# A change to a kernel

A Trainium2 kernel in raw Bass for eight cores. Each change is traced through the code before it is run; then its result is given, and at the end why.

## The inputs

From the reference program:

~~~python
kernel_name = 'mk_macaron_d1_jaxref_1024_4806f2'
def setup_inputs(seed: int = 0):
    np.random.seed(seed)
    _w = jnp.asarray
    def _L0_attn_setup():
        import jax, jax.numpy as jnp
        import numpy as np
        DIM = 1024
        NUM_HEADS = 16
        HEAD_DIM = DIM // NUM_HEADS
        EPS = 1e-06
        def _xavier(key, shape, gain=0.1):
            fan_in, fan_out = (shape[1], shape[0])
            limit = gain * np.sqrt(6.0 / (fan_in + fan_out))
            return jax.random.uniform(key, shape, jnp.float32, -limit, limit)
        def _phi(x):
            return jax.nn.elu(x) + 1.0
        key = jax.random.key(seed)
        kx, kq, kk, kv, ko = jax.random.split(key, 5)
        B, N = (4, 4096)
        return {'x': jax.random.normal(kx, (B, N, DIM), jnp.float32), 'Wq': _xavier(kq, (DIM, DIM)), 'bq': jnp.zeros((DIM,), jnp.float32), 'Wk': _xavier(kk, (DIM, DIM)), 'bk': jnp.zeros((DIM,), jnp.float32), 'Wv': _xavier(kv, (DIM, DIM)), 'bv': jnp.zeros((DIM,), jnp.float32), 'Wo': _xavier(ko, (DIM, DIM)), 'bo': jnp.zeros((DIM,), jnp.float32)}
    _L0_attn_in = _L0_attn_setup()
    def _L0_ffn_setup():
        import jax, jax.numpy as jnp
        import numpy as np
        key = jax.random.key(seed)
        kx, kw = jax.random.split(key)
        x = jax.random.normal(kx, (32, 4096, 1024), dtype=jnp.float32)
        weight = jax.random.normal(kw, (1024, 1024), dtype=jnp.float32) * 0.01
        return {'x': x, 'weight': weight}
    _L0_ffn_in = _L0_ffn_setup()
    _d = {
        "L0_attn_x": _L0_attn_in["x"],
        "L0_attn_Wq": _L0_attn_in["Wq"],
        "L0_attn_bq": _L0_attn_in["bq"],
        "L0_attn_Wk": _L0_attn_in["Wk"],
        "L0_attn_bk": _L0_attn_in["bk"],
        "L0_attn_Wv": _L0_attn_in["Wv"],
        "L0_attn_bv": _L0_attn_in["bv"],
        "L0_attn_Wo": _L0_attn_in["Wo"],
        "L0_attn_bo": _L0_attn_in["bo"],
        "L0_ffn_weight": _L0_ffn_in["weight"],
    }
    _x0 = _d["L0_attn_x"]
    _d["L0_attn_x"] = jax.random.normal(jax.random.fold_in(jax.random.key(seed), 1), (32, 2048, 1024), dtype=_x0.dtype)
    del _x0
    return _d
~~~

## The kernel

This version passes the check below.

~~~python
import numpy as np
from contextlib import ExitStack
import concourse.bass as bass
import concourse.mybir as mybir
from concourse.bass_utils import run_bass_kernel_spmd
F32 = mybir.dt.float32
BF16 = mybir.dt.bfloat16
AF = mybir.ActivationFunctionType
ALU = mybir.AluOpType
NCORE = 8
SEQ_PER_CORE = 4
SEQ_LEN = 2048
D = 1024
P = 128
NJ = SEQ_LEN // P
NT = SEQ_PER_CORE * NJ
HD = 64
LN_EPS = 1e-5
ATT_EPS = 1e-6
NX = 4
NY = 3
NXY = NX + NY
NA = 6
LF = 2
LX = LF + 1
LQ = 2
LN = NJ + 1
LA = LN + 4
LO = LA + 2
YALL = NT - 19
NEND = NT + LQ - LN
NS = 8
HEADS = ((0, 2), (3, 1))
def xbuf(t):
    return t if t < NS else (t - NS) % NX
def xuse(t):
    return 1 if t < NS else (t - NS) // NX + 1 + (xbuf(t) < NS)
def ybuf(t):
    return NX + t % NY if t < YALL else (t - YALL) % NXY
def yuse(t):
    return sum(ybuf(j) == ybuf(t) for j in range(t + 1))
def upto(n):
    return min(max(n, 0), NT)
def build_nc():
    nc = bass.Bass("TRN2", target_bir_lowering=False)
    x = nc.dram_tensor("x", [SEQ_PER_CORE, SEQ_LEN, D], F32, kind="ExternalInput").ap()
    wqT = nc.dram_tensor("wqT", [D, D], F32, kind="ExternalInput").ap()
    wkT = nc.dram_tensor("wkT", [D, D], F32, kind="ExternalInput").ap()
    wvT = nc.dram_tensor("wvT", [D, D], F32, kind="ExternalInput").ap()
    woT = nc.dram_tensor("woT", [D, D], F32, kind="ExternalInput").ap()
    wfT = nc.dram_tensor("wfT", [D, D], F32, kind="ExternalInput").ap()
    bqc = nc.dram_tensor("bqc", [P, 8], F32, kind="ExternalInput").ap()
    bk = nc.dram_tensor("bk", [1, D], F32, kind="ExternalInput").ap()
    bvh = nc.dram_tensor("bvh", [2, D // 2], F32, kind="ExternalInput").ap()
    bo = nc.dram_tensor("bo", [1, D], F32, kind="ExternalInput").ap()
    out = nc.dram_tensor("out", [SEQ_PER_CORE, SEQ_LEN, D], F32, kind="ExternalOutput").ap()
    y1scr = nc.dram_tensor("y1scr", [NT, P, D], F32, kind="Internal").ap()
    def tok(ap3, t):
        return ap3[t // NJ, (t % NJ) * P:(t % NJ + 1) * P, :]
    es = ExitStack()
    with es:
        sb = lambda name, shape, dt: es.enter_context(nc.sbuf_tensor(name, shape, dt))
        sem = lambda name: es.enter_context(nc.semaphore(name))
        sw = sb("sw", [P, 8, D], BF16)
        wk = sb("wk", [P, 8, D], BF16)
        wv = sb("wv", [P, 8, D], BF16)
        wq = sb("wq", [P, 8, D], BF16)
        wo = sb("wo", [P, 8, D], BF16)
        xy = sb("xy", [P, NXY, D], F32)
        u0 = sb("u0", [P, D], BF16)
        u0fm = sb("u0fm", [P, 8, P], BF16)
        u1 = sb("u1", [P, D], BF16)
        u1fm = sb("u1fm", [P, 2, 4, 8, P], BF16)
        kb = sb("kb", [P, D], BF16)
        ek = sb("ek", [P, D], BF16)
        vb = sb("vb", [P, 2 * 8, 66], BF16)
        att = sb("att", [P, NA, 8, 512], BF16)
        stg = att[:, 0:4, :, :].rearrange("p g a b -> p (g a b)").bitcast(F32).rearrange("p (s n) -> p s n", n=D)
        flat2 = lambda ap: ap.rearrange("p a b -> p (a b)")
        x7 = flat2(att[:, 3, 0:4, :]).bitcast(F32)
        xb = lambda t: x7 if t == NXY else xy[:, xbuf(t), :]
        phk = lambda z: flat2(att[:, 4 + z // 4, 2 * (z % 4):2 * (z % 4) + 2, :]) if z < NS else ek[:, :]
        u1b = lambda f: flat2(att[:, 2, 2 * (f % 4):2 * (f % 4) + 2, :]) if f < NS else u1[:, :]
        rd = sb("rd", [P, 2, 512], F32)
        bz = rd[:, 0, :].rearrange("p (c e) -> p c e", e=HD)
        u2 = sb("u2", [P, D], BF16)
        u2fm = sb("u2fm", [P, 2, 8, P], BF16)
        u0b = lambda a: ek[:, :] if a < NS and a % 2 else u0[:, :]
        u0f = lambda f: u2fm[:, f % 2, :, :] if f < NS else u0fm[:, :, :]
        kbb = lambda i: u2[:, :] if i < NS and i % 2 else kb[:, :]
        ident = sb("ident", [P, P], BF16)
        kvz = sb("kvz", [P, 8, HD], BF16)
        zrep = sb("zrep", [P, 8, HD], BF16)
        bk1 = sb("bk1", [P, D], F32)
        bvb = sb("bvb", [P, 8, HD], F32)
        bob = sb("bob", [P, D], F32)
        bqs = sb("bqs", [P, 8], F32)
        bq1 = sb("bq1", [P, 8], F32)
        epsc = sb("epsc", [P, 1], F32)
        epsa = sb("epsa", [P, 1], F32)
        neg1 = sb("neg1", [P, 1], F32)
        st = sb("st", [P, 3, 2, 6], F32)
        mv1 = sb("mv1", [P, NS, 2], F32)
        mv2 = sb("mv2", [P, 2, 2], F32)
        mv3 = sb("mv3", [P, 2, 2], F32)
        ln1 = sb("ln1", [P, NS, 1], F32)
        ln2 = sb("ln2", [P, 2, 1], F32)
        ln3 = sb("ln3", [P, 2, 1], F32)
        rs1 = sb("rs1", [P, NS, 1], F32)
        nm1 = sb("nm1", [P, NS, 1], F32)
        rs2 = sb("rs2", [P, 2, 1], F32)
        rs3 = sb("rs3", [P, 2, 1], F32)
        nm3 = sb("nm3", [P, 2, 1], F32)
        pA = es.enter_context(nc.psum_tensor("pA", [P, 2, 512], F32))
        pB = es.enter_context(nc.psum_tensor("pB", [P, 2, 512], F32))
        pC = es.enter_context(nc.psum_tensor("pC", [P, 2, 512], F32))
        pKV = es.enter_context(nc.psum_tensor("pKV", [P, 2, 512], F32))
        pKv = pKV[:, :, 0:264].rearrange("p b (c e) -> p b c e", e=66)
        pT = pKV[:, :, :].bitcast(BF16).rearrange("p b (c n) -> p b c n", n=P)
        fps = lambda f: pB if f < NS and f % 2 else pA
        kps = lambda i: pC if i < NS and i % 2 == 0 else pB
        flat = lambda ps: ps[:, :, :].rearrange("p b n -> p (b n)")
        gMem, gBk, gBq, gBias = sem("gMem"), sem("gBk"), sem("gBq"), sem("gBias")
        gWq, gWk, gWv, gWo = sem("gWq"), sem("gWk"), sem("gWv"), sem("gWo")
        gStg = [sem(f"gStg{b}") for b in range(8)]
        sSw = sem("sSw")
        vNm1, sU0, sT0, sT1, tT0, tT1 = [sem(n) for n in ("vNm1", "sU0", "sT0", "sT1", "tT0", "tT1")]
        dX = [sem(f"dX{b}") for b in range(NS)]
        dU0T = sem("dU0T")
        dU1T = [sem(f"dU1T{b}") for b in range(8)]
        dU2T = [sem(f"dU2T{b}") for b in range(2)]
        dY1s = [sem(f"dY1s{b}") for b in range(NS)]
        dY1o = [sem(f"dY1o{b}") for b in range(NX)]
        dY1i = [sem(f"dY1i{b}") for b in range(NXY)]
        dOut = [sem(f"dOut{b}") for b in range(NXY)]
        vC, vBk, vMv1, vU0, vY1, vMv2, vU1 = [sem(n) for n in ("vC", "vBk", "vMv1", "vU0", "vY1", "vMv2", "vU1")]
        vBz, vKvz, vKb, vPhiK, vQ, vAt = [sem(n) for n in ("vBz", "vKvz", "vKb", "vPhiK", "vQ", "vAt")]
        vYb, vY2, vMv3, vNm, vY3 = [sem(n) for n in ("vYb", "vY2", "vMv3", "vNm", "vY3")]
        sC, sR1, sR2, sR3, sEK, sV, sEQ, sLd, sRd, sU2 = [
            sem(n) for n in ("sC", "sR1", "sR2", "sR3", "sEK", "sV", "sEQ", "sLd", "sRd", "sU2")]
        tF, tKV, tK, tV, tN, tQ, tA, tF2 = [sem(n) for n in ("tF", "tKV", "tK", "tV", "tN", "tQ", "tA", "tF2")]
        block = es.enter_context(nc.Block())
        SLOTS = range(NT + LO)
        def spilled(e, j):
            if j < NS:
                e.wait_ge(dY1s[j], 16)
            else:
                e.wait_ge(dY1o[xbuf(j)], 16 * ((j - NS) // NX + 1))
        @block.sync
        def _(e):
            def load_x(a):
                e.dma_start(out=xb(a), in_=tok(x, a)).then_inc(dX[xbuf(a)], 16)
            load_x(0)
            for c in range(8):
                e.dma_start(out=stg[:, c, :], in_=wfT[c * P:(c + 1) * P, :]).then_inc(gStg[c], 16)
                if c % 2:
                    if c < 7:
                        load_x((c + 1) // 2)
            for a in range(4, NS):
                if a == 7:
                    e.wait_ge(sSw, 8)
                load_x(a)
            e.wait_ge(gWv, 16)
            for f in range(NS):
                e.wait_ge(vY1, f + 1)
                e.dma_start(out=y1scr[f], in_=xb(f)).then_inc(dY1s[f], 16)
            for i in SLOTS:
                f = i + LF
                if NS <= f < NT:
                    e.wait_ge(vU1, f + 1)
                    e.wait_ge(tQ, 8 * (f // 4 - 1))
                    e.dma_start(out=u1fm[:, (f // 4) % 2, f % 4, :, :], in_=u1[:, :],
                                transpose=True).then_inc(dU1T[f % 8], 16)
                a = i + LX
                if NS <= a < NT:
                    e.wait_ge(vU0, a - NS + 1)
                    e.wait_ge(tF, a)
                    e.dma_start(out=u0fm[:, :, :], in_=u0[:, :], transpose=True).then_inc(dU0T, 16)
                if NS <= a + 2 < NT:
                    j = a + 2 - NX if a + 2 >= NS + NX else a + 2 - NS
                    e.wait_ge(vU1, j + 1)
                    spilled(e, j)
                    load_x(a + 2)
                o = i - LO
                if 0 <= o < NT:
                    e.wait_ge(vY3, o + 1)
                    e.dma_start(out=tok(out, o), in_=xy[:, ybuf(o), :]).then_inc(dOut[ybuf(o)], 16)
                t = i - LA
                if 0 <= t < NT:
                    e.wait_ge(sU2, t + 1)
                    if t >= 2:
                        e.wait_ge(tF2, t - 1)
                    e.dma_start(out=u2fm[:, t % 2, :, :], in_=u2[:, :],
                                transpose=True).then_inc(dU2T[t % 2], 16)
            e.wait_ge(vY3, NT)
            for b in range(NXY):
                e.wait_ge(dOut[b], 16 * sum(ybuf(t) == b for t in range(NT)))
        @block.gpsimd
        def _(e):
            e.memset(epsc[:, :], LN_EPS).then_inc(gMem, 1)
            e.memset(epsa[:, :], ATT_EPS).then_inc(gMem, 1)
            e.memset(neg1[:, :], -1.0).then_inc(gMem, 1)
            e.memset(vb[:, :, HD:66], 1.0).then_inc(gMem, 1)
            e.memset(ident[:, :], 1.0).then_inc(gMem, 1)
            e.wait_ge(gMem, 5)
            e.affine_select(out=ident[:, :], in_=ident[:, :], pattern=[[-1, P]], compare_op=ALU.is_equal,
                            fill=0.0, base=0, channel_multiplier=1).then_inc(gMem, 1)
            e.wait_ge(sSw, 6)
            e.dma_start(out=wk[:, :, :], in_=wkT.rearrange("(c p) d -> p c d", p=P)).then_inc(gWk, 16)
            e.dma_start(out=bk1[:, :], in_=bk[0:1, :].broadcast_to([P, D])).then_inc(gBk, 16)
            e.dma_start(out=wv[:, :, :], in_=wvT.rearrange("(c p) d -> p c d", p=P)).then_inc(gWv, 16)
            e.dma_start(out=bqs[:, :], in_=bqc[:, :]).then_inc(gBq, 16)
            e.dma_start(out=wq[:, :, :], in_=wqT.rearrange("(c p) d -> p c d", p=P)).then_inc(gWq, 16)
            for i in SLOTS:
                if i == 6:
                    e.dma_start(out=bvb[0:64, :, :].rearrange("p c e -> p (c e)"),
                                in_=bvh[0:1, :].broadcast_to([64, D // 2])).then_inc(gBias, 16)
                    e.dma_start(out=bvb[64:128, :, :].rearrange("p c e -> p (c e)"),
                                in_=bvh[1:2, :].broadcast_to([64, D // 2])).then_inc(gBias, 16)
                    e.dma_start(out=bob[:, :], in_=bo[0:1, :].broadcast_to([P, D])).then_inc(gBias, 16)
                f = i + LF
                if NS <= f < NT:
                    e.wait_ge(vY1, f + 1)
                    e.dma_start(out=y1scr[f], in_=xb(f)).then_inc(dY1o[xbuf(f)], 16)
                if 8 <= i < 16:
                    c = i - 8
                    for half, head in enumerate(HEADS[c % 2]):
                        head = 4 * (c // 2) + head
                        e.dma_start(out=wo[half * HD:(half + 1) * HD, c, :],
                                    in_=woT[head * HD:(head + 1) * HD, :]).then_inc(gWo, 16)
                t = i - LA + 1
                if 0 <= t < NT:
                    b = ybuf(t)
                    if yuse(t) >= 2:
                        e.wait_ge(dOut[b], 16 * (yuse(t) - 1))
                    else:
                        spilled(e, max(j for j in range(NT) if xbuf(j) == b))
                    spilled(e, t)
                    e.dma_start(out=xy[:, b, :], in_=y1scr[t]).then_inc(dY1i[b], 16)
        vn = [0]
        def vsync(v, ins):
            vn[0] += 1
            ins.then_inc(vC, 1)
            v.wait_ge(vC, vn[0])
        def bn_two(v, s, src):
            v.bn_stats(st[:, s, 0, :], src[:, 0:512])
            vsync(v, v.bn_stats(st[:, s, 1, :], src[:, 512:1024]))
        def aggr(v, s, mv):
            return v.bn_aggr(mv, st[:, s, :, :].rearrange("p a b -> p (a b)"))
        def phi_q(v, q, k):
            c = 2 * (q % 4) + k
            dst = att[:, (q // 4) % NA, c, :]
            v.wait_ge(sEQ, 2 * q + k + 1)
            vsync(v, v.tensor_scalar(dst, dst, 1.0, None, ALU.min))
            v.scalar_tensor_tensor(dst, pA[:, k, :], bq1[:, c:c + 1], dst, ALU.add, ALU.max).then_inc(vQ, 1)
        def phi_k(v, i):
            v.wait_ge(sEK, i + 1)
            vsync(v, v.tensor_scalar(phk(i), phk(i), 1.0, None, ALU.min))
            v.tensor_tensor(phk(i), phk(i), kbb(i), ALU.max).then_inc(vPhiK, 1)
        def mult_attn(v, n, k):
            num = (pB, pC)[k] if n < NEND else (pA, pKV)[k]
            v.wait_ge(sRd, 2 * n + k + 1)
            v.tensor_tensor(att[:, (n // 4) % NA, 2 * (n % 4) + k, :], num[:, 1, :], rd[:, k, :],
                            ALU.mult).then_inc(vAt, 1)
        def kv_state(v, s):
            v.wait_ge(tKV, NJ * (s + 1))
            if s == 0:
                v.wait_ge(gBias, 48)
            if s >= 1:
                v.wait_ge(tN, 2 * NJ * s)
                v.wait_ge(vAt, 2 * NJ * s)
            for b in range(2):
                c4 = slice(4 * b, 4 * b + 4)
                zb = pKv[:, b, :, HD:HD + 1].broadcast_to([P, 4, HD])
                v.tensor_tensor(bz[:, c4, :], bvb[:, c4, :], zb, ALU.mult).then_inc(vBz, 1)
                v.tensor_copy(zrep[:, c4, :], zb)
                v.wait_ge(vBz, 2 * s + b + 1)
                kv = v.tensor_tensor(kvz[:, c4, :], pKv[:, b, :, 0:HD], bz[:, c4, :], ALU.add)
            kv.then_inc(vKvz, 1)
        @block.vector
        def _(v):
            def norm0(a):
                v.wait_ge(sR1, a + 1)
                if a == NS:
                    v.wait_ge(tT0, NS)
                else:
                    v.wait_ge(dU0T, 16 * (a - NS))
                v.tensor_scalar(u0[:, :], xb(a), mv1[:, a % NS, 0:1], rs1[:, a % NS, :],
                                ALU.subtract, ALU.mult).then_inc(vU0, 1)
            def stats0(a):
                v.wait_ge(dX[xbuf(a)], 16 * xuse(a))
                bn_two(v, 0, xb(a))
                if a >= NS:
                    v.wait_ge(sR1, a - NS + 1)
                aggr(v, 0, mv1[:, a % NS, :]).then_inc(vMv1, 1)
            def neg_mean0(a):
                v.wait_ge(vMv1, a + 1)
                v.tensor_scalar(nm1[:, a, :], mv1[:, a, 0:1], -1.0, None, ALU.mult).then_inc(vNm1, 1)
            def stats1(f):
                v.wait_ge(vY1, f + 1)
                bn_two(v, 1, xb(f))
                if f >= 2:
                    v.wait_ge(sR2, f - 1)
                aggr(v, 1, mv2[:, f % 2, :]).then_inc(vMv2, 1)
            def resid1(f):
                v.wait_ge(tF, f + 1)
                v.scalar_tensor_tensor(xb(f), flat(fps(f)), 0.5, xb(f), ALU.mult, ALU.add).then_inc(vY1, 1)
            def norm1(f):
                v.wait_ge(sR2, f + 1)
                v.tensor_scalar(u1b(f), xb(f), mv2[:, f % 2, 0:1], rs2[:, f % 2, :],
                                ALU.subtract, ALU.mult).then_inc(vU1, 1)
            def k_half(i, h):
                v.wait_ge(tK, 2 * i + h + 1)
                if h == 0 and i >= 2:
                    v.wait_ge(vPhiK, i - 1 if i < NS else i)
                v.tensor_tensor(kbb(i)[:, h * 512:(h + 1) * 512], kps(i)[:, h, :],
                                bk1[:, h * 512:(h + 1) * 512], ALU.add).then_inc(vKb, 1)
            for a in range(4):
                stats0(a)
                neg_mean0(a)
            for f in range(NS):
                resid1(f)
                if f == 0:
                    v.wait_ge(sSw, 8)
                stats1(f)
                if f + 4 < NS:
                    stats0(f + 4)
                    neg_mean0(f + 4)
                if f >= 4:
                    v.wait_ge(tT1, f - 3)
                norm1(f)
            v.wait_ge(gBk, 16)
            v.tensor_scalar(bk1[:, :], bk1[:, :], 1.0, None, ALU.add).then_inc(vBk, 1)
            v.wait_ge(vBk, 1)
            for i in range(NS):
                if i == 1:
                    v.wait_ge(sU0, NS)
                for h in range(2):
                    k_half(i, h)
                if i >= 1:
                    phi_k(v, i - 1)
            phi_k(v, NS - 1)
            for i in SLOTS:
                a, f, n, q, z, t, o = i + LX, i + LF, i - LN, i - LQ, i - 1, i - LA, i - LO
                hasF, hasN, hasQ = 0 <= f < NT, 0 <= n < NT, 0 <= q < NT
                last = 0 <= z < NT and z % NJ == NJ - 1
                hasF = hasF and f >= NS
                if NS <= a < NT:
                    stats0(a)
                if hasN and hasF:
                    v.wait_ge(tN, 2 * n + 2)
                    mult_attn(v, n, 0)
                if hasF:
                    resid1(f)
                if hasN and hasF:
                    mult_attn(v, n, 1)
                if last and hasF:
                    kv_state(v, z // NJ)
                if hasF:
                    stats1(f)
                if NS <= i < NT:
                    k_half(i, 0)
                if hasF:
                    if f > NS:
                        v.wait_ge(dU1T[(f - 1) % 8], 16 * ((f - 1) // 8))
                    norm1(f)
                if NS <= i < NT:
                    k_half(i, 1)
                if NS <= a < NT:
                    norm0(a)
                if NS <= i < NT:
                    phi_k(v, i)
                if hasQ:
                    if q == 0:
                        v.wait_ge(gBq, 16)
                        vsync(v, v.tensor_scalar(bq1[:, :], bqs[:, :], 1.0, None, ALU.add))
                    phi_q(v, q, 0)
                if hasN and hasQ and not hasF:
                    v.wait_ge(tN, 2 * n + 2)
                    mult_attn(v, n, 0)
                    mult_attn(v, n, 1)
                if last and not hasF:
                    kv_state(v, z // NJ)
                if hasQ:
                    phi_q(v, q, 1)
                if 0 <= t < NT:
                    yb = xy[:, ybuf(t), :]
                    v.wait_ge(dY1i[ybuf(t)], 16 * yuse(t))
                    v.tensor_tensor(yb, yb, bob[:, :], ALU.add).then_inc(vYb, 1)
                    v.wait_ge(tA, t + 1)
                    v.wait_ge(vYb, t + 1)
                    v.tensor_tensor(yb, flat(pB), yb, ALU.add).then_inc(vY2, 1)
                if hasN and not hasQ:
                    v.wait_ge(tN, 2 * n + 2)
                    mult_attn(v, n, 0)
                    mult_attn(v, n, 1)
                if 0 <= t < NT:
                    v.wait_ge(vY2, t + 1)
                    bn_two(v, 2, yb)
                    if t >= 2:
                        v.wait_ge(sU2, t - 1)
                    aggr(v, 2, mv3[:, t % 2, :]).then_inc(vMv3, 1)
                    v.wait_ge(vMv3, t + 1)
                    v.tensor_scalar(nm3[:, t % 2, :], mv3[:, t % 2, 0:1], -1.0, None, ALU.mult).then_inc(vNm, 1)
                if 0 <= o < NT:
                    v.wait_ge(tF2, o + 1)
                    yb = xy[:, ybuf(o), :]
                    v.scalar_tensor_tensor(yb, flat(pC), 0.5, yb, ALU.mult, ALU.add).then_inc(vY3, 1)
        sn = [0]
        def rstd(e, var, tmp, dst, done):
            sn[0] += 1
            e.activation(tmp, var, AF.Ln, bias=epsc[:, :]).then_inc(sC, 1)
            e.wait_ge(sC, sn[0])
            e.activation(dst, tmp, AF.Exp, scale=-0.5).then_inc(done, 1)
        def rden(e, den, dst, k):
            e.activation(dst, den, AF.Ln, bias=epsa[:, :]).then_inc(sLd, 1)
            e.wait_ge(sLd, k)
            e.activation(dst, dst, AF.Exp, scale=-1.0).then_inc(sRd, 1)
        @block.scalar
        def _(e):
            def rstd1(a):
                e.wait_ge(vMv1, a + 1)
                if a >= 2 * NS:
                    e.wait_ge(vU0, a - 2 * NS + 1)
                rstd(e, mv1[:, a % NS, 1:2], ln1[:, a % NS, :], rs1[:, a % NS, :], sR1)
            def rstd2(f):
                e.wait_ge(vMv2, f + 1)
                if f >= 2:
                    e.wait_ge(vU1, f - 1)
                rstd(e, mv2[:, f % 2, 1:2], ln2[:, f % 2, :], rs2[:, f % 2, :], sR2)
            def norm0(a):
                rstd1(a)
                e.wait_ge(sR1, a + 1)
                e.wait_ge(vNm1, a + 1)
                sn[0] += 1
                e.activation(nm1[:, a, :], nm1[:, a, :], AF.Identity, scale=rs1[:, a, :]).then_inc(sC, 1)
                e.wait_ge(sC, sn[0])
                if a >= 2:
                    e.wait_ge(tT0, a - 1)
                e.activation(u0b(a), xb(a), AF.Identity, bias=nm1[:, a, :], scale=rs1[:, a, :]).then_inc(sU0, 1)
            def evict0(a):
                e.wait_ge(tT0, a + 1)
                if a >= 2:
                    e.wait_ge(tF, a - 1)
                e.copy(u0f(a), pT[:, 0, :, :]).then_inc(sT0, 1)
            def evict1(f):
                e.wait_ge(tT1, f + 1)
                e.copy(u1fm[:, f // 4, f % 4, :, :], pT[:, 1, :, :]).then_inc(sT1, 1)
            def sign(c):
                e.wait_ge(gStg[c], 16)
                e.sign(sw[:, c, :], stg[:, c, :]).then_inc(sSw, 1)
            def exp_k(i):
                e.wait_ge(vKb, 2 * i + 2)
                e.activation(phk(i), kbb(i), AF.Exp, bias=neg1[:, :]).then_inc(sEK, 1)
            def rdens(n):
                x_, y_ = (pB, pC) if n < NEND else (pA, pKV)
                e.wait_ge(tN, 2 * n + 1)
                if n >= 1:
                    e.wait_ge(vAt, 2 * n)
                rden(e, x_[:, 0, :], rd[:, 0, :], 2 * n + 1)
                rden(e, y_[:, 0, :], rd[:, 1, :], 2 * n + 2)
            e.wait_ge(gMem, 6)
            norm0(0)
            for c in range(0, 2):
                sign(c)
            evict0(0)
            norm0(1)
            for c in range(2, 4):
                sign(c)
            evict0(1)
            norm0(2)
            for c in range(4, 6):
                sign(c)
            norm0(3)
            for c in range(6, 8):
                sign(c)
            for f in range(NS):
                if f + 2 < NS:
                    evict0(f + 2)
                rstd2(f)
                if f + 4 < NS:
                    norm0(f + 4)
                if f >= 2:
                    evict1(f - 2)
            for i in range(NS):
                if i < 2:
                    evict1(NS - 2 + i)
                exp_k(i)
            for i in SLOTS:
                a, f, n, q, t = i + LX, i + LF, i - LN, i - LQ, i - LA
                hasF, hasN, hasQ = 0 <= f < NT, 0 <= n < NT, 0 <= q < NT
                hasF = hasF and f >= NS
                if hasN and not hasQ or hasN and hasF:
                    rdens(n)
                if NS <= a < NT:
                    rstd1(a)
                if hasF:
                    rstd2(f)
                if NS <= i < NT:
                    e.wait_ge(tKV, i)
                    exp_k(i)
                if q == 0:
                    e.wait_ge(gBq, 16)
                if hasQ and q % 4 == 0 and q // 4 >= NA:
                    e.wait_ge(tA, 4 * (q // 4 - NA + 1))
                for k in range(2):
                    if hasQ:
                        c = 2 * (q % 4) + k
                        e.wait_ge(tQ, 2 * q + k + 1)
                        e.activation(att[:, (q // 4) % NA, c, :], pA[:, k, :], AF.Exp,
                                     bias=bqs[:, c:c + 1]).then_inc(sEQ, 1)
                    if k == 0 and hasN and hasQ and not hasF:
                        rdens(n)
                if 0 <= i < NT:
                    if i >= 1:
                        e.wait_ge(tKV, i)
                    for h in range(2):
                        e.wait_ge(tV, 2 * i + h + 1)
                        e.copy(vb[:, 8 * h:8 * h + 8, 0:HD],
                               pC[:, h, :].rearrange("p (g e) -> p g e", e=HD)).then_inc(sV, 1)
                if 0 <= t < NT:
                    e.wait_ge(vMv3, t + 1)
                    rstd(e, mv3[:, t % 2, 1:2], ln3[:, t % 2, :], rs3[:, t % 2, :], sR3)
                    e.wait_ge(sR3, t + 1)
                    e.wait_ge(vNm, t + 1)
                    sn[0] += 1
                    e.activation(nm3[:, t % 2, :], nm3[:, t % 2, :], AF.Identity, scale=rs3[:, t % 2, :]).then_inc(sC, 1)
                    e.wait_ge(sC, sn[0])
                    if t >= 1:
                        e.wait_ge(dU2T[(t - 1) % 2], 16 * ((t - 1) // 2 + 1))
                    e.activation(u2[:, :], xy[:, ybuf(t), :], AF.Identity, bias=nm3[:, t % 2, :],
                                 scale=rs3[:, t % 2, :]).then_inc(sU2, 1)
        def proj_half(e, dst, lhs, w_sb, h):
            for c in range(8):
                mm = e.matmul(dst, lhs(c), w_sb[:, c, h * 512:(h + 1) * 512], start=(c == 0), stop=(c == 7))
            return mm
        @block.tensor
        def _(e):
            def den_num(i, kb_done):
                n, t, o = i - LN, i - LA, i - LO
                X, Y = (pB, pC) if n < NEND else (pA, pKV)
                e.wait_ge(vKvz, n // NJ + 1)
                e.wait_ge(vQ, 2 * n + 2 if n < NEND else 2 * NT)
                if n >= 1:
                    e.wait_ge(vAt, 2 * n)
                e.wait_ge(vKb, kb_done)
                e.wait_ge(sV, 2 * upto(i))
                if n < NEND:
                    if t >= 1:
                        e.wait_ge(vY2, upto(t))
                    if o >= 1:
                        e.wait_ge(vY3, upto(o))
                g, c = (n // 4) % NA, 2 * (n % 4)
                for bank, w in ((0, zrep), (1, kvz)):
                    e.matmul(X[0:HD, bank, :], w[0:HD, c, :], att[0:HD, g, c, :],
                             start=True, stop=True, tile_position=(0, 0))
                    e.matmul(Y[HD:P, bank, :], w[HD:P, c, :], att[HD:P, g, c, :],
                             start=True, stop=True, tile_position=(HD, HD))
                    e.matmul(X[HD:P, bank, :], w[0:HD, c + 1, :], att[0:HD, g, c + 1, :],
                             start=True, stop=True, tile_position=(0, HD))
                    e.matmul(Y[0:HD, bank, :], w[HD:P, c + 1, :], att[HD:P, g, c + 1, :],
                             start=True, stop=True, tile_position=(HD, 0)).then_inc(tN, 1)
            def ffn(f, i, hasN):
                e.wait_ge(vY1, f)
                if f < NS:
                    e.wait_ge(sT0, f + 1)
                else:
                    e.wait_ge(dU0T, 16 * (f - NS + 1))
                for h in range(2):
                    mm = proj_half(e, fps(f)[:, h, :], lambda c: u0f(f)[:, c, :], sw, h)
                    if h == 0 and hasN:
                        den_num(i, 2 * i)
                mm.then_inc(tF, 1)
            def transp0(a):
                e.wait_ge(sU0, a + 1)
                if a >= 1:
                    e.wait_ge(sT0, a)
                for c in range(8):
                    mm = e.transpose(pT[:, 0, c, :], u0b(a)[:, c * P:(c + 1) * P], ident[:, :])
                mm.then_inc(tT0, 1)
            def transp1(f):
                e.wait_ge(vU1, f + 1)
                if f >= 1:
                    e.wait_ge(sT1, f)
                for c in range(8):
                    mm = e.transpose(pT[:, 1, c, :], u1b(f)[:, c * P:(c + 1) * P], ident[:, :])
                mm.then_inc(tT1, 1)
            def kv_update(z):
                e.wait_ge(vPhiK, z + 1)
                e.wait_ge(sV, 2 * z + 2)
                if z == 0:
                    e.wait_ge(sT1, NS)
                elif z % NJ == 0:
                    e.wait_ge(vKvz, z // NJ)
                for hd in range(16):
                    r, c = HD * (hd % 2), hd // 2
                    mm = e.matmul(pKv[r:r + HD, c // 4, c % 4, :], phk(z)[:, hd * HD:(hd + 1) * HD], vb[:, hd, :],
                                  start=(z % NJ == 0 and c % 4 == 0), stop=(z % NJ == NJ - 1 and c % 4 == 3),
                                  tile_position=(0, r), skip_group_check=True)
                mm.then_inc(tKV, 1)
            def proj_k(i, h):
                proj_half(e, kps(i)[:, h, :], lambda c: u1fm[:, (i // 4) % 2, i % 4, c, :], wk, h).then_inc(tK, 1)
            e.wait_ge(gMem, 6)
            transp0(0)
            e.wait_ge(sT0, 1)
            for c in range(8):
                if c == 2:
                    transp0(1)
                e.wait_ge(sSw, c + 1)
                for h in range(2):
                    mm = e.matmul(pA[:, h, :], u0f(0)[:, c, :], sw[:, c, h * 512:(h + 1) * 512],
                                  start=(c == 0), stop=(c == 7))
            mm.then_inc(tF, 1)
            transp0(2)
            for f in range(1, NS):
                if f >= 2:
                    e.wait_ge(vY1, f - 1)
                e.wait_ge(sT0, f + 1)
                for h in range(2):
                    mm = proj_half(e, fps(f)[:, h, :], lambda c: u0f(f)[:, c, :], sw, h)
                mm.then_inc(tF, 1)
                if f + 2 < NS:
                    transp0(f + 2)
                if f >= 2:
                    transp1(f - 2)
            e.wait_ge(gWk, 16)
            for i in range(NS):
                e.wait_ge(sT1, i + 1)
                if i == 1:
                    e.wait_ge(vY1, NS)
                if i >= 2:
                    e.wait_ge(vKb, 2 * i - 2)
                for h in range(2):
                    proj_k(i, h)
                if i < 2:
                    transp1(NS - 2 + i)
            for i in SLOTS:
                f, n, q, t, o, z = i + LF, i - LN, i - LQ, i - LA, i - LO, i - 1
                hasF, hasN, hasQ = NS <= f < NT, 0 <= n < NT, 0 <= q < NT
                if hasN and not hasQ:
                    den_num(i, 2 * NT)
                if hasF:
                    if q >= 1:
                        e.wait_ge(vQ, 2 * q)
                    ffn(f, i, hasN)
                if 0 <= z < NT and f >= NS:
                    kv_update(z)
                if NS <= i < NT:
                    e.wait_ge(dU1T[i % 8], 16 * (i // 8))
                    e.wait_ge(vKb, 2 * i)
                    if t >= 1:
                        e.wait_ge(vY2, t)
                    nb = upto(n + 1) if hasF else upto(n)
                    for h in range(2):
                        if nb >= 1:
                            e.wait_ge((sLd, vAt)[h], 2 * nb - 1)
                        proj_k(i, h)
                if hasQ:
                    g = q // 4
                    e.wait_ge(vY1, max(NS, upto(f + 1)))
                    if q == 0:
                        e.wait_ge(gWq, 16)
                    if q >= 1:
                        e.wait_ge(vQ, 2 * q)
                    if q % 4 == 0:
                        for j in range(q, q + 4):
                            if j >= NS:
                                e.wait_ge(dU1T[j % 8], 16 * (j // 8))
                for k in range(2):
                    if hasQ:
                        c = 2 * (q % 4) + k
                        for kc in range(8):
                            mm = e.matmul(pA[:, k, :], wq[:, kc, c * P:(c + 1) * P], u1fm[:, g % 2, :, kc, :],
                                          start=(kc == 0), stop=(kc == 7))
                        mm.then_inc(tQ, 1)
                    if k == 0 and hasN and hasQ and not hasF:
                        den_num(i, 2 * upto(i + 1))
                if 0 <= z and f < NS:
                    kv_update(z)
                if 0 <= i < NT:
                    if i == 0:
                        e.wait_ge(gWv, 16)
                        e.wait_ge(vKb, 2 * NS)
                    if o >= 1:
                        e.wait_ge(vY3, o)
                    if i >= 1:
                        e.wait_ge(sV, 2 * i)
                    for h in range(2):
                        if n >= 0:
                            e.wait_ge((sLd, vAt)[h], 2 * n + 2)
                        proj_half(e, pC[:, h, :], lambda c: u1fm[:, (i // 4) % 2, i % 4, c, :], wv, h).then_inc(tV, 1)
                nd = min(n + 1, NEND)
                if 0 <= t < NT:
                    if t == 0:
                        e.wait_ge(gWo, 256)
                    e.wait_ge(vAt, 8 * (t // 4 + 1))
                    e.wait_ge(vKb, 2 * upto(i + 1))
                    if t >= 1:
                        e.wait_ge(vY2, t)
                    for h in range(2):
                        e.wait_ge((sLd, vAt)[h], 2 * nd - 1)
                        mm = proj_half(e, pB[:, h, :],
                                       lambda c: att[:, (t // 4) % NA, c, (t % 4) * P:(t % 4 + 1) * P], wo, h)
                    mm.then_inc(tA, 1)
                if 0 <= o < NT:
                    e.wait_ge(dU2T[o % 2], 16 * (o // 2 + 1))
                    e.wait_ge(sV, 2 * upto(i + 1))
                    if o >= 1:
                        e.wait_ge(vY3, o)
                    for h in range(2):
                        e.wait_ge((sLd, vAt)[h], 2 * nd)
                        mm = proj_half(e, pC[:, h, :], lambda c: u2fm[:, o % 2, c, :], sw, h)
                    mm.then_inc(tF2, 1)
    return nc
def kernel(L0_attn_x, L0_attn_Wq, L0_attn_bq, L0_attn_Wk, L0_attn_bk,
           L0_attn_Wv, L0_attn_bv, L0_attn_Wo, L0_attn_bo, L0_ffn_weight):
    xs = np.ascontiguousarray(np.asarray(L0_attn_x, dtype=np.float32))
    wqT = np.ascontiguousarray(np.asarray(L0_attn_Wq, dtype=np.float32).T)
    wkT = np.ascontiguousarray(np.asarray(L0_attn_Wk, dtype=np.float32).T)
    wvT = np.ascontiguousarray(np.asarray(L0_attn_Wv, dtype=np.float32).T)
    woT = np.ascontiguousarray(np.asarray(L0_attn_Wo, dtype=np.float32).T)
    wfT = np.ascontiguousarray(np.asarray(L0_ffn_weight, dtype=np.float32).T)
    biases = {
        "bqc": np.ascontiguousarray(np.asarray(L0_attn_bq, dtype=np.float32).reshape(8, P).T),
        "bk": np.ascontiguousarray(np.asarray(L0_attn_bk, dtype=np.float32).reshape(1, D)),
        "bvh": np.ascontiguousarray(
            np.asarray(L0_attn_bv, dtype=np.float32).reshape(8, 2, HD).transpose(1, 0, 2).reshape(2, D // 2)),
        "bo": np.ascontiguousarray(np.asarray(L0_attn_bo, dtype=np.float32).reshape(1, D)),
    }
    nc = build_nc()
    in_maps = []
    for k in range(NCORE):
        m = {"x": np.ascontiguousarray(xs[k*SEQ_PER_CORE:(k+1)*SEQ_PER_CORE]),
             "wqT": wqT, "wkT": wkT, "wvT": wvT, "woT": woT, "wfT": wfT}
        m.update(biases)
        in_maps.append(m)
    res = run_bass_kernel_spmd(nc, in_maps, core_ids=list(range(NCORE)))
    return np.concatenate([np.asarray(res.results[k]["out"]) for k in range(NCORE)], axis=0)
~~~

## The check

Each version is built for the chip and then run in the instruction-level simulator with its race detector on. The run must end, and the outputs must be finite and agree with the reference within bounds. A version can fail by a data race, a semaphore race, a deadlock, NaN or inf, wrong values, a read of memory that it has not written, or a refusal by the build. The simulator fills memory that was never written with NaN and refuses most reads of bytes that still belong to an earlier tile.

## Change 1, to the kernel above

~~~diff
--- before.py
+++ after.py
@@ -27,7 +27,8 @@
 LN = NJ + 1
 LA = LN + 4
 LO = LA + 2
-YALL = NT - 19
+YALL = NT - 24
+NLATE = NT - 2
 NEND = NT + LQ - LN
 NS = 8
 HEADS = ((0, 2), (3, 1))
@@ -119,6 +120,7 @@
         pT = pKV[:, :, :].bitcast(BF16).rearrange("p b (c n) -> p b c n", n=P)
         fps = lambda f: pB if f < NS and f % 2 else pA
         kps = lambda i: pC if i < NS and i % 2 == 0 else pB
+        ops = lambda o: pA if o == NLATE else pC
         flat = lambda ps: ps[:, :, :].rearrange("p b n -> p (b n)")
         gMem, gBk, gBq, gBias = sem("gMem"), sem("gBk"), sem("gBq"), sem("gBias")
         gWq, gWk, gWv, gWo = sem("gWq"), sem("gWk"), sem("gWv"), sem("gWo")
@@ -228,8 +230,10 @@
                         head = 4 * (c // 2) + head
                         e.dma_start(out=wo[half * HD:(half + 1) * HD, c, :],
                                     in_=woT[head * HD:(head + 1) * HD, :]).then_inc(gWo, 16)
-                t = i - LA + 1
-                if 0 <= t < NT:
+                for t in (range(i - LA + 1, i - LA + 2) if i < YALL + LA else
+                          range(i - LA + 1 + (i > YALL + LA), i - LA + 3)):
+                    if not 0 <= t < NT:
+                        continue
                     b = ybuf(t)
                     if yuse(t) >= 2:
                         e.wait_ge(dOut[b], 16 * (yuse(t) - 1))
@@ -405,7 +409,7 @@
                 if 0 <= o < NT:
                     v.wait_ge(tF2, o + 1)
                     yb = xy[:, ybuf(o), :]
-                    v.scalar_tensor_tensor(yb, flat(pC), 0.5, yb, ALU.mult, ALU.add).then_inc(vY3, 1)
+                    v.scalar_tensor_tensor(yb, flat(ops(o)), 0.5, yb, ALU.mult, ALU.add).then_inc(vY3, 1)
         sn = [0]
         def rstd(e, var, tmp, dst, done):
             sn[0] += 1
@@ -477,11 +481,11 @@
             for f in range(NS):
                 if f + 2 < NS:
                     evict0(f + 2)
+                if f >= 2:
+                    evict1(f - 2)
                 rstd2(f)
                 if f + 4 < NS:
                     norm0(f + 4)
-                if f >= 2:
-                    evict1(f - 2)
             for i in range(NS):
                 if i < 2:
                     evict1(NS - 2 + i)
@@ -705,11 +709,13 @@
                 if 0 <= o < NT:
                     e.wait_ge(dU2T[o % 2], 16 * (o // 2 + 1))
                     e.wait_ge(sV, 2 * upto(i + 1))
-                    if o >= 1:
-                        e.wait_ge(vY3, o)
+                    if o == NLATE:
+                        e.wait_ge(vAt, 2 * NT)
+                    elif o >= 1:
+                        e.wait_ge(vY3, o if o < NLATE else o - 1)
                     for h in range(2):
                         e.wait_ge((sLd, vAt)[h], 2 * nd)
-                        mm = proj_half(e, pC[:, h, :], lambda c: u2fm[:, o % 2, c, :], sw, h)
+                        mm = proj_half(e, ops(o)[:, h, :], lambda c: u2fm[:, o % 2, c, :], sw, h)
                     mm.then_inc(tF2, 1)
     return nc
 def kernel(L0_attn_x, L0_attn_Wq, L0_attn_bq, L0_attn_Wk, L0_attn_bk,
~~~

### Trace

1. The hunks, in order.
 - Constants: `YALL` goes from 45 to 40 (`NT` is 64) and `NLATE = 62` is new. This moves `ybuf`/`yuse`, so the `xy` buffers and the targets on `dY1i` and `dOut` change.
 - `ops(o)`: `pA` for o = 62, otherwise `pC`.
 - gpsimd: the reload loop of `y1scr[t]` may issue two tiles in one slot.
 - vector: the final residual reads `ops(o)`.
 - scalar: in the start-up loop `evict1(f - 2)` moves ahead of `rstd2(f)` and `norm0(f + 4)`.
 - tensor: the last FFN writes `ops(o)`; for o = 62 it waits `vAt`, and for o = 63 it waits `vY3` at 62.

2. Numbers: LF = 2, LN = 17, LA = 21, LO = 23, NEND = 49. In the reload loop, i = 60 gives t = 40 and i = 61 (not below `YALL + LA` = 61) gives range(41, 43), so 41 and 42. Then i = 62 gives range(43, 44) and i = 63 gives 44. The last is t = 63 at i = 82; later slots give t ≥ 64 and `continue`. Every tile is loaded exactly once, in order, so the `dY1i` counts agree with `yuse`.

3. Buffers: t = 39 is in 4 + 39 % 3 = 4. From t = 40 on, (t - 40) % 7 gives 40→0, 41→1, 42→2, 43→3, 44→4, 45→5, 46→6, 47→0. Buffers 0 to 3 carry x tiles until the end: `xbuf(60..63)` is (52..55) % 4 = 0, 1, 2, 3. So tiles 40 to 43 take over buffers last used by x tiles 60 to 63. For all four `yuse` is 1, and the branch taken is `spilled(e, max(j for j in range(NT) if xbuf(j) == b))`, then `spilled(e, t)`.

4. What does `spilled(e, 60 + b)` prove? It waits `dY1o[b]` at 16 * 14, the completion of the store issued after `e.wait_ge(vY1, f + 1)`. `vY1` is raised by `resid1(f)`. The vector engine still reads `xb(f)` afterwards: `stats1(f)` through `bn_two(v, 1, xb(f))`, and `norm1(f)` through `v.tensor_scalar(u1b(f), xb(f), ...)`. The store therefore does not prove that those reads are over. Some other wait on the gpsimd queue must do so, so each of the four tiles is tested.

5. Tile 40 (i = 60, buffer 0, against `norm1(60)` in vector slot 58). At i = 59 tile 39 waited `dOut[4]` for tile 36, whose store waited `vY3` at 37, raised in vector slot 59. Before that, slot 59 waited `dU1T[60 % 8]` ahead of `norm1(61)`, which implies `vU1` at 61. So `norm1(60)` is finished; this one is ordered.

6. Tile 41 (i = 61, buffer 1, `norm1(61)` in slot 59). In the same i, earlier in the code, f = 63 made the gpsimd queue wait `vY1` at 64, raised by `resid1(63)` in vector slot 61. Slot 60 lies before it and waited `dU1T[61 % 8]`, hence `vU1` at 62. Ordered.

7. Tile 42 (also i = 61, buffer 2, `norm1(62)` in slot 60). The same wait on `vY1` at 64 covers it: `resid1(63)` stands after `norm1(62)` on the vector queue. The Trainium skill's VectorE page says the next operation does not start until the pipe empties and the PSUM page calls that queue strict FIFO, so a later increment follows the earlier read. The vector-engine page's warning concerns data read by the next operation, not this read before an outside write. Closed.

8. Tile 43 (i = 62, buffer 3, against `stats1(63)` and `norm1(63)`, both in vector slot 61 and both after `resid1(63)`). The gpsimd waits between the spill of f = 63 and this load are:
 - at i = 61, tile 41: `spilled(61)`, `spilled(41)`;
 - at i = 61, tile 42: `spilled(62)`, `spilled(42)`;
 - at i = 62: f = 64, so no spill; then `spilled(63)` and `spilled(43)`.
 Each is a completion of a store, and the latest vector event behind any of them is `vY1` at 64. There is no `vU1` wait on this queue, and no `dOut` wait after tile 39, whose `vY3` at 37 belongs to slot 59.

9. Does another path order it? `spilled(63)` is the store of the same buffer, which begins once `resid1(63)` ends. Meanwhile the vector queue runs `mult_attn`, `stats1(63)`, `k_half(61, 0)`, the wait on `dU1T[62 % 8]`, then `norm1(63)`, which itself waits `sR2` at 64. Nothing on that path holds the load. The load writes `xy[:, 3, :]` while `bn_stats` and the `tensor_scalar` may still be reading it. This is an unordered read and write in SBUF.

10. Was it ordered with `YALL` = 45? Then buffer 3 was first reused by tile 48 at i = 68. Tile 44 at i = 64 (buffer 6) waited `dOut[6]` for tile 41, which needs `vY3` at 42 from vector slot 64, past `norm1(63)` in slot 61. That cover came from the `dOut` wait, and with 40 the last such wait lies two slots too early.

11. Later reloads: tile 44 (buffer 4) waits `dOut[4]` at 16 * 14, meaning tile 39, stored in sync slot 62. Tile 47 waits tile 40's output, from slot 63, at i = 66. No cycle is formed.

12. `pA` for o = 62 (slot 85): its last users are `den_num(63)` in slot 80, `rdens(63)` and `mult_attn(63)`. `vAt` at 128 follows all three. For o = 63, `pC` was last read by o = 61, that is `vY3` at 62. The vector reads `ops(o)` after `tF2` at o + 1. Closed.

13. Scalar reordering: `evict1(f - 2)` needs `transp1(f - 2)`, which needs `norm1(f - 2)` with `rstd2(f - 2)` from two trips earlier, and the tensor queue past FFN f, which needs `sT0` at f + 1 (`evict0(f)`, trip f - 2) and `vY1` at f - 1. For f = 2, `transp0(4)` needs `sU0` at 5, from `norm0(4)` in trip 0. No wait reaches work placed after the moved line, so no deadlock.

14. Weighing: the arithmetic, the PSUM change and the reordering hold. The reload of tile 43 into buffer 3 is ordered only behind the spill of x tile 63, not behind `stats1(63)` and `norm1(63)`. The missing order holds on every schedule, so the race detector should report a data race; wrong values would be only its possible consequence.

Verdict before the run: it fails with a data race (chance of passing: 6 in 100).

### Result

The version failed with a data race.

~~~text
RaceCondition: Single-core race (core 0)
WRITE(xy) without proper synchronization with prior op READ(xy) which is DVE instruction #1445, but this WRITE is only synchronized with DVE instructions through #1439. The current op is SDMA packets on SWDGE queue 0 (qPoolDynamic) engines 0,1,2,3,4,5,6,7,8,9,10,11,12,13,14,15 (#123 on engine 0).
Prior Instruction I-4387 : DVE TensorScalarPtr out=[dt.bfloat16@u1_set:[[1024, 128], [1, 1024]]] in=[dt.float32@xy_set+3072:[[7168, 128], [1, 1024]], dt.float32@mv2_set+2:[[4, 128], [1, 1]], dt.float32@rs2_set+1:[[2, 128], [1, 1]]] op0=AluOpType.subtract reverse0=False op1=AluOpType.mult reverse1=False apply_transpose=False is_tensor_scalar_addr=False is_scalar_tensor_tensor=False is_tensor_tensor_scan=False negate_second_output=False  update:S[vU1]++1
Current Instruction I-1187 :  PL DMACopy out=[dt.float32@xy_set+3072:[[7168, 128], [1, 1024]]] in=[dt.float32@y1scr_set+5636096:[[1024, 128], [1, 1024]]] queue=qPoolDynamic mode=Copy oob_is_err=True cce_op=AluOpType.bypass single_packet=False ant_dge_precooked=False  update:S[dY1i3]+=16
~~~

## Trying a fix

Step 8 of the trace found it: y1scr_set+5636096 is tile 43 and xy_set+3072 buffer 3. Instruction #1445, indexing mv2 and rs2 at 1 and raising vU1, is norm1(63). A repair can supply vU1 at 64 on the Pool queue before that load.

~~~diff
--- before.py
+++ after.py
@@ -239,5 +239,7 @@
                         e.wait_ge(dOut[b], 16 * (yuse(t) - 1))
                     else:
-                        spilled(e, max(j for j in range(NT) if xbuf(j) == b))
+                        last_x = max(j for j in range(NT) if xbuf(j) == b)
+                        e.wait_ge(vU1, last_x + 1)
+                        spilled(e, last_x)
                     spilled(e, t)
                     e.dma_start(out=xy[:, b, :], in_=y1scr[t]).then_inc(dY1i[b], 16)
~~~

The wait places norm1(60) to norm1(63), and the stats1 reads before them, ahead of loads 40 to 43. For tiles 0 to 2 it asks only 5 to 7. norm1(63) stands in vector slot 61 before tile 40 is used, and needs no load issued after tile 43, so no cycle appears. Later dOut targets, pA at o = 62 and the moved eviction recount well; a hidden fault there is the remaining risk. Chance of passing: 91 in 100.

The patched version passed the check.

The run confirms that the added `vU1` wait closes the race and brings no deadlock in the simulator; the patched version was not run on a chip. The patch cures the fault. It gives up only the overlap of tile 43's reload with `stats1(63)` and `norm1(63)`, which was the fault; for tiles 40 to 42 the order already held. The moved `evict1` and the `pA` switch were not tested alone.

## Why change 1 failed

The deciding rule, from code and message, is that a finished store does not by itself order other reads of its source: the limit #1439 is `resid1(63)`, the last vector event behind that store. Before the change, the `dOut[6]` wait of step 10 happened to cover those reads. A chip could be harmed too: the Trainium skill's overview calls unsynchronised concurrent access a real hazard; not run.

The trace in hindsight. The forecast of a data race was right. Steps 8 and 9 decided it, and "through #1439" bears them out. Step 10's account of the older `YALL` recounts correctly.

One step leans on a partial quotation: step 7's "the next operation does not start until the pipe empties" omits that page's "A next op that is not held starts earlier". Its order for tile 42 rests on the queue being strict FIFO, with several instructions between `norm1(62)` and `resid1(63)`.

The pass of the patched version settles, for the simulator, the questions of deadlock, `pA` and the moved `evict1` in steps 11 to 13. No second fault showed; the `stats1(63)` reads belong to the same race, and the repair's wait covers them.

To carry over. When a buffer rotation is moved earlier, check at each buffer's first reuse that the overwriting DMA is ordered, directly or through other waits, after every reader of the old tile; the completion of one store from it does not cover later vector reads, and an earlier wait on the same queue may have been hiding that.
